# A change to a kernel

A Trainium2 kernel in raw Bass. Each change is traced through the code before it is run; then its result is given, and at the end why.

## The inputs

From the reference program:

~~~python
kernel_name = 'mk_decoder_preln_d2_seqx_r8_3f4345'
~~~

The reference program's inputs, by name, type and shape:

~~~text
x: float32 [8, 256, 128]
ctx_1024: float32 [8, 256, 128]
fside_BxSxS2_0: float32 [8, 256, 256]
L0_attn_W: float32 [768, 128]
L0_attn_b: float32 [768]
L0_attn_Wd: float32 [128, 256]
L0_xattn_Wq: float32 [128, 128]
L0_xattn_bq: float32 [128]
L0_xattn_Wk: float32 [128, 128]
L0_xattn_bk: float32 [128]
L0_xattn_Wv: float32 [128, 128]
L0_xattn_bv: float32 [128]
L0_xattn_Wo: float32 [128, 128]
L0_xattn_bo: float32 [128]
L0_xattn_distance_scaling: float32 []
L0_ffn_router_w: float32 [8, 128]
L0_ffn_w1: float32 [8, 128, 512]
L0_ffn_w2: float32 [8, 512, 128]
L1_attn_Wq: float32 [128, 128]
L1_attn_Wk: float32 [128, 128]
L1_attn_Wv: float32 [128, 128]
L1_attn_Wo: float32 [128, 128]
L1_attn_Wg: float32 [16, 128]
L1_attn_bg: float32 [16]
L1_xattn_ig_kernel: float32 [384, 4]
L1_xattn_ig_bias: float32 [4]
L1_xattn_fg_kernel: float32 [384, 4]
L1_xattn_fg_bias: float32 [4]
L1_xattn_outnorm_weight: float32 [4, 32]
L1_ffn_Wg: float32 [8, 128]
L1_ffn_W1: float32 [8, 128, 512]
L1_ffn_b1: float32 [8, 512]
L1_ffn_W2: float32 [8, 512, 128]
L1_ffn_b2: float32 [8, 128]
~~~

## The kernel

This version passes the check below. Parts that the changes do not touch are left out, as marked.

~~~python
from contextlib import ExitStack
from functools import partial
import numpy as np
import concourse.bass as bass
from concourse import mybir
F32 = mybir.dt.float32
BF16 = mybir.dt.bfloat16
ALU = mybir.AluOpType
ACT = mybir.ActivationFunctionType
AX_X = mybir.AxisListType.X
P = 128
B, S, D = 8, 256, 128
NT = S // P
E0 = 256
EH = E0 // P
H, HD = 16, 8
NE, FF = 8, 512
FC = FF // P
TOPK = 2
CAPACITY = int(1.25 * B * S * TOPK / NE) + 1
MH, MD = 4, 32
PARTS = 3
PAIRS = PARTS * PARTS
GROUP = 32
UNITS = NT * (H // 2)
BIG = 3.0e38
def side_by_side(*lanes):
    at = [[next(g, None), n, g] for n, g in enumerate(lanes)]
    while any(x[0] is not None for x in at):
        x = min((x for x in at if x[0] is not None), key=lambda x: (x[0], x[1]))
        x[0] = next(x[2], None)
def one_by_one(*blocks):
    for b in blocks:
        yield from b
def in_order(steps):
    for place, step in sorted(steps, key=lambda x: x[0]):
        yield place
        step()
def within(block, first, last):
    for place in block:
        yield first + (last - first) * place
class Signal:
    def __init__(self, nc, ctx, name, per, base=0):
        self.sem = ctx.enter_context(nc.semaphore(name))
        self.per = per
        self.base = base
    def at(self, k, n):
        assert n > 0 or self.base > 0, "a wait must be against a value above zero"
        return k * self.per + (self.base + n)
def decoder(nc, a, out):
    with ExitStack() as ctx:
        def sb(name, shape, dt=F32):
            return ctx.enter_context(nc.sbuf_tensor(name, shape, dt))
        def sig(name, per, base=0):
            return Signal(nc, ctx, name, per, base)
        bank = [ctx.enter_context(nc.psum_tensor(f"bank{i}", [P, 512], F32)) for i in range(8)]
# ... lines 57 to 73 left out
        dscale_abs = sb("dscale_abs", [P, 1])
        tiny = sb("tiny", [P, 1])
        w_l = sb("w_l", [P, 4, D])
        wg_l = sb("wg_l", [P, H, HD])
        wg_raw = sb("wg_raw", [P, H])
        bg_l = sb("bg_l", [P, 1])
        w_route = sb("w_route", [P, 2, NE])
        w_up = sb("w_up", [P, 2, NE, FF])
        w_down = sb("w_down", [P, 2, NE, FC, D])
        b_up = sb("b_up", [P, NE * FC])
        b_down = sb("b_down", [NE, D])
        gk_raw = sb("gk_raw", [P, 3, 2 * MH])
        gk = sb("gk", [P, 2, 36])
# ... lines 87 to 89 left out
        x_e0 = sb("x_e0", [P, NT, D])
# ... lines 91 to 148 left out
        gT = scratch(7, S)
# ... lines 150 to 168 left out
        bounce_q = nc.dram_tensor("bounce_q", (2 * PARTS - 1, P, S), BF16, kind="Internal").ap()
        bounce_k = nc.dram_tensor("bounce_k", (PARTS, P, S), BF16, kind="Internal").ap()
        passed_dve = ctx.enter_context(nc.semaphore("passed_dve"))
        passed_pool = ctx.enter_context(nc.semaphore("passed_pool"))
        weights_in = ctx.enter_context(nc.semaphore("weights_in"))
        setup_done = ctx.enter_context(nc.semaphore("setup_done"))
        dve_step = ctx.enter_context(nc.semaphore("dve_step"))
        experts_loaded = ctx.enter_context(nc.semaphore("experts_loaded"))
# ... lines 177 to 180 left out
        front_done = sig("front_done", 1, base=1)
# ... lines 182 to 214 left out
        attn_y = sig("attn_y", 1)
# ... lines 216 to 234 left out
        lin_vg = sig("lin_vg", 2)
# ... lines 236 to 252 left out
        c_ready = sig("c_ready", MH)
        h_psum = sig("h_psum", MH)
        hvar_ready = sig("hvar_ready", 1)
        hrstd_ready = sig("hrstd_ready", 1)
        def unit_at(u):
            return 0.26 + 0.68 * u / UNITS
        OPEN_DOWNS = [4, 7]
        NORM_AT, TURN_AT = [0.035, 0.11], [0.05, 0.13]
        ROUTE_AT, CHOICE_AT, GATE_AT = [0.07, 0.165], [0.10, 0.27], [0.105, 0.28]
        UP_AT = [[0.08, 0.09, 0.11, 0.22, 0.43, 0.44, 0.50, 0.52],
                 [0.17, 0.175, 0.202, 0.204, 0.206, 0.208, 0.22, 0.23]]
        RANK_AT = [0.53, 0.346]
        DOWN_AT = [[0.54, 0.57, 0.75, 0.85, 0.01, 0.07, 0.09, 0.10],
                   [0.388, 0.473, 0.558, 0.643, 0.728, 0.813, 0.958, 0.03]]
        ADD_AT = [[0.543, 0.573, 0.753, 0.853, 0.014, 0.073, 0.093, 0.103],
                  [0.431, 0.516, 0.601, 0.686, 0.771, 0.856, 0.9601, 0.033]]
        def lin_at(i):
            return 0.14 + 0.06 * i
        def head_at(h):
            return 0.70 + 0.05 * h
        def course(eng, front, middle, tail, opening, closing):
            side_by_side(front(0))
            side_by_side(front(1), one_by_one(within(opening(0, 0), -1, 0), closing(0, 0)))
            side_by_side(middle(0), opening(0, 1))
            with eng.Fori(0, B - 2) as k:
                side_by_side(front(k + 2), tail(k), one_by_one(closing(0, k + 1), opening(1, k)))
                side_by_side(middle(k + 1), one_by_one(closing(1, k), opening(0, k + 2)))
            side_by_side(tail(B - 2), closing(0, B - 1))
            side_by_side(middle(B - 1), one_by_one(within(opening(1, B - 2), -0.1, 0.85), within(closing(1, B - 2), 0.85, 0.9)))
            side_by_side(one_by_one(tail(B - 1), opening(1, B - 1), closing(1, B - 1)))
        setup_loads = []
        def setup_load(eng, dst, src):
            setup_loads.append(1)
            eng.dma_start(dst, src).then_inc(weights_in, 16)
        SETUP_OPS = 16
        block = ctx.enter_context(nc.Block())
        @block.sync
        def _(sp):
            for s in (front_done, dist_taken, ctx_taken, x_stored):
                sp.sem_inc(s.sem, s.base)
            def load_front(k):
# ... lines 294 to 309 left out
            def experts_in(l):
                sp.dma_start(w_up[:, l], a["w_up"][l].rearrange("e d f -> d e f")).then_inc(experts_loaded, 16)
                sp.dma_start(w_down[:, l], a["w_down"][l].rearrange("e (c p) d -> p e c d", p=P)).then_inc(experts_loaded, 16)
# ... lines 313 to 328 left out
            def store(k):
                sp.wait_ge(expert_added[1].sem, expert_added[1].at(k, NE))
                sp.dma_start(out[bass.ds(k, 1)].rearrange("o p n d -> p (o n) d"), x_e1[:]).then_inc(x_stored.sem, 16)
# ... lines 332 to 350 left out
        LOADS = len(setup_loads)
        @block.gpsimd
        def _(pool):
            nc.gpsimd.memset(mhalf[:], -0.5).then_inc(setup_done, 1)
            nc.gpsimd.memset(tiny[:], 1e-9).then_inc(setup_done, 1)
            nc.gpsimd.memset(v_pad[:], 0.0).then_inc(setup_done, 1)
            nc.gpsimd.memset(ctx_tok[:, :, :, MD:MD + 1], 1.0).then_inc(setup_done, 1)
            nc.gpsimd.memset(u36[:], 0.0).then_inc(setup_done, 1)
            nc.gpsimd.memset(taken[:], 0.0).then_inc(setup_done, 1)
            pool.wait_ge(setup_done, SETUP_OPS)
            def inverse_root(j, k):
                pool.wait_ge(var_ready[j].sem, var_ready[j].at(k, 1))
                nc.gpsimd.tensor_tensor(norms[j].rstd[:], norms[j].ve[:], mhalf[:, 0:NT], ALU.pow).then_inc(rstd_ready[j].sem, 1)
            def front(k):
                yield 0.0
                inverse_root(0, k)
                yield 0.18
                inverse_root(1, k)
            def opening(l, k):
                yield NORM_AT[l]
                inverse_root(2 if l == 0 else 5, k)
            def closing(l, k):
                yield from ()
            def middle(k):
                yield 0.0
                inverse_root(3, k)
                yield 0.44
                inverse_root(4, k)
                for h in range(MH):
                    yield head_at(h)
                    pool.wait_ge(decay_exp.sem, decay_exp.at(k, h + 1))
                    pool.sem_inc(passed_pool, 1)
                    d = decay[:, h % 2, 0:3:2, :]
                    nc.gpsimd.affine_select(out=d, in_=d, compare_op=ALU.is_ge, fill=0.0, base=0,
                                            pattern=[[0, 2], [1, P]], channel_multiplier=-1).then_inc(decay_cut.sem, 1)
            def tail(k):
                yield 0.02
                pool.wait_ge(hvar_ready.sem, hvar_ready.at(k, 1))
                nc.gpsimd.tensor_tensor(mstat[:, 3], mstat[:, 2], mhalf[:], ALU.pow).then_inc(hrstd_ready.sem, 1)
            course(pool, front, middle, tail, opening, closing)
        @block.scalar
        def _(act):
            act.wait_ge(setup_done, SETUP_OPS)
            def turn_out(j, src, k):
                act.wait_ge(xnT_psum[j].sem, xnT_psum[j].at(k, 1))
                nc.scalar.copy(norms[j].xnT[:], src[:, 0:S]).then_inc(xnT_ready[j].sem, 1)
            def front(k):
                yield 0.0
                act.wait_ge(dist_loaded.sem, dist_loaded.at(k, 16))
                nc.scalar.activation(nb[:], dist[:], ACT.Ln, bias=tiny[:, 0:1]).then_inc(log_dist.sem, 1)
                yield 0.03
                turn_out(0, bank[6], k)
                yield 0.06
                for c in range(3 * EH):
                    act.wait_ge(rnn_proj.sem, rnn_proj.at(k, (c // EH + 1) * EH))
                    nc.scalar.activation((sf, si, sh)[c // EH][:, c % EH], bank[3 + c // EH][:, (c % EH) * S:(c % EH + 1) * S],
                                         ACT.Sigmoid, bias=b_rnn[:, c:c + 1]).then_inc(rnn_sig.sem, 1)
                yield 0.20
                turn_out(1, bank[7], k)
                act.wait_ge(qkv_psum.sem, qkv_psum.at(k, 1))
                nc.scalar.activation(qk_f[:, 0], bank[3][:, 0:S], ACT.Identity, bias=bq_scaled[:, 0:1],
                                     scale=-HD ** -0.5).then_inc(qk_sb.sem, 1)
                act.wait_ge(qkv_psum.sem, qkv_psum.at(k, 2))
                nc.scalar.activation(qk_f[:, 1], bank[4][:, 0:S], ACT.Identity, bias=b_xqk[:, 1:2]).then_inc(qk_sb.sem, 1)
                def turned_copy(u):
                    act.wait_ge(p_turned.sem, p_turned.at(k, u + 1))
                    if u >= 2:
                        act.wait_ge(pv_done.sem, pv_done.at(k, u - 1))
                    nc.scalar.copy(pT[:, u % 2], bank[5 + u % 2][:]).then_inc(pT_odd.sem, 1)
                for u in range(UNITS):
                    yield unit_at(u)
                    act.wait_ge(s_biased.sem, s_biased.at(k, u + 1))
                    if u >= 3:
                        act.wait_ge(p_turned.sem, p_turned.at(k, u - 2))
                    for j in range(2):
                        last = nc.scalar.activation(prob[:, u % 3, j], sc[:, u % 3, j], ACT.Exp, scale=-1.0,
                                                    bias=mneg[:, 2 * u + j:2 * u + j + 1],
                                                    accum_out=esum[:, 2 * u + j:2 * u + j + 1])
                    last.then_inc(p_ready.sem, 1)
                    if u >= 2 and u % 2 == 1:
                        turned_copy(u - 2)
                yield 0.957
                turned_copy(UNITS - 1)
                yield 0.97
                act.wait_ge(pv_done.sem, pv_done.at(k, UNITS))
                nc.scalar.copy(attnT[:], bank[7][:, 0:S]).then_inc(oT_ready.sem, 1)
            def hidden(l, k, e):
                for c2 in range(FC // 2):
                    up = bank[c2][:].rearrange("p (c t) -> p c t", c=2)
                    act.wait_ge(up_psum[l].sem, up_psum[l].at(k, e * FC // 2 + c2 + 1))
                    if l == 0:
                        nc.scalar.activation(hid[:, e, 2 * c2:2 * c2 + 2], up, ACT.Tanh, scale=0.5).then_inc(tanh_ready.sem, 1)
                    else:
                        for c in range(2):
                            f = e * FC + 2 * c2 + c
                            last = nc.scalar.activation(hid[:, e, 2 * c2 + c], up[:, c], ACT.Gelu, bias=b_up[:, f:f + 1])
                        last.then_inc(hid_ready[l].sem, 1)
            def opening(l, k):
                yield TURN_AT[l] + 0.01
                turn_out(2 if l == 0 else 5, bank[0], k)
                def choice():
                    act.wait_ge(route_in[l].sem, route_in[l].at(k, 1))
                    nc.scalar.activation(ex[:], ex[:], ACT.Exp).then_inc(route_exp[l].sem, 1)
                yield from in_order([(CHOICE_AT[l] + 0.001, choice)] + [(UP_AT[l][e], partial(hidden, l, k, e)) for e in range(NE)])
            def closing(l, k):
                yield from ()
            def middle(k):
                yield 0.03
                turn_out(3, bank[7], k)
                yield 0.08
                for i in range(2):
                    act.wait_ge(elu_in.sem, elu_in.at(k, i + 1))
                    nc.scalar.activation(eluv[:, i], tmin[:, i], ACT.Exp).then_inc(elu_exp.sem, 1)
                act.wait_ge(lin_proj.sem, lin_proj.at(k, 3))
                nc.scalar.copy(vT, bank[5][:, 0:S]).then_inc(lin_vg.sem, 1)
                act.wait_ge(lin_proj.sem, lin_proj.at(k, 4))
                nc.scalar.activation(gT, bank[6][:, 0:S], ACT.Sigmoid, bias=bg_l[:, 0:1]).then_inc(lin_vg.sem, 1)
                yield 0.46
                turn_out(4, bank[7], k)
                yield 0.53
                act.wait_ge(fabs_ready.sem, fabs_ready.at(k, 1))
                nc.scalar.activation(fabs, fabs, ACT.Exp, scale=-1.0).then_inc(fexp_ready.sem, 1)
                act.wait_ge(fexp_ready.sem, fexp_ready.at(k, 1))
                nc.scalar.activation(fln, fabs, ACT.Ln, bias=1.0).then_inc(fln_ready.sem, 1)
                yield 0.66
                act.wait_ge(uT_ready.sem, uT_ready.at(k, 1))
                nc.scalar.activation(efm[:], uT[:, :, 32:32 + MH], ACT.Exp, scale=-1.0).then_inc(efm_ready.sem, 1)
                for h in range(MH):
                    yield head_at(h)
                    act.wait_ge(mb_psum.sem, mb_psum.at(k, 2 * (h // 2) + 2))
                    if h >= 2:
                        act.wait_ge(c_ready.sem, c_ready.at(k, h - 1))
                    mb = bank[5 + h // 2][:, (h % 2) * S:(h % 2 + 1) * S]
                    nc.scalar.activation(decay[:, h % 2, 0:2, :], mb.rearrange("p (b t) -> p b t", b=2), ACT.Exp, bias=uT[:, 0, h:h + 1])
                    nc.scalar.activation(decay[:, h % 2, 2, :], mb[:, P:S], ACT.Exp, bias=uT[:, 1, h:h + 1]).then_inc(decay_exp.sem, 1)
            def tail(k):
                yield from ()
            course(act, front, middle, tail, opening, closing)
        @block.tensor
        def _(pe):
            pe.wait_ge(weights_in, 16 * LOADS)
            pe.wait_ge(setup_done, SETUP_OPS)
            def alone():
                pe.wait_ge(setup_done, SETUP_OPS)
            def tok(n):
                return slice(n * P, (n + 1) * P)
            def half(n):
                return slice(n * S, (n + 1) * S)
            def turn(j, dst, k):
                pe.wait_ge(xn_ready[j].sem, xn_ready[j].at(k, 1))
                for n in range(NT):
                    last = nc.tensor.transpose(dst[:, tok(n)], norms[j].xn[:, n], ident[:])
                last.then_inc(xnT_psum[j].sem, 1)
            def front(k):
                yield 0.02
                turn(0, bank[6], k)
# ... lines 507 to 585 left out
                last.then_inc(attn_y.sem, 1)
            def up(l, k, e):
                for c in range(FC):
                    if e >= 1 and c % 2 == 0:
# ... lines 590 to 592 left out
                    if c % 2 == 1:
                        last.then_inc(up_psum[l].sem, 1)
            def down(l, k, e):
                if e >= 1:
                    pe.wait_ge(expert_added[l].sem, expert_added[l].at(k, e))
# ... lines 598 to 601 left out
                pe.wait_ge(hid_ready[l].sem, hid_ready[l].at(k, (e + 1) * FC // 2))
                for n in range(NT):
                    for c in range(FC):
                        last = nc.tensor.matmul(bank[2][:, tok(n)], hid[:, e, c, tok(n)],
                                                w_down[:, l, e, c], start=(c == 0), stop=(c == FC - 1))
                last.then_inc(down_psum[l].sem, 1)
            def opening(l, k):
                j = 2 if l == 0 else 5
                yield TURN_AT[l]
                turn(j, bank[0], k)
                yield ROUTE_AT[l]
                pe.wait_ge(xnT_ready[j].sem, xnT_ready[j].at(k, 1))
                for n in range(NT):
                    last = nc.tensor.matmul(bank[2][:, n * NE:(n + 1) * NE], ne.xnT[:, tok(n)], w_route[:, l], start=True, stop=True)
                last.then_inc(logits_psum[l].sem, 1)
                pe.wait_ge(experts_loaded, 32 * (l + 1))
                def rank():
                    pe.wait_ge(sel_ready.sem, sel_ready.at(k, 1))
                    for n in range(NT):
                        r = bank[2][:, n * NE:(n + 1) * NE]
                        for m in range(n):
                            nc.tensor.matmul(r, ones[:], sel[:, m], start=(m == 0), stop=False)
                        nc.tensor.matmul(r, earlier[:], sel[:, n], start=(n == 0), stop=True)
                    for m in range(NT):
                        last = nc.tensor.matmul(bank[2][:, NT * NE:(NT + 1) * NE], ones[:], sel[:, m],
                                                start=(m == 0), stop=(m == NT - 1))
                    last.then_inc(rank_psum.sem, 1)
                def turn_gates():
                    pe.wait_ge(gate_ready.sem, gate_ready.at(k, 1))
                    for n in range(NT):
                        last = nc.tensor.transpose(bank[2][0:NE, tok(n)], gate[:, n], ident[:])
                    last.then_inc(gateT_psum.sem, 1)
                def bias_of_down():
                    pe.wait_ge(gateT_ready.sem, gateT_ready.at(k, 1))
                    for n in range(NT):
                        last = nc.tensor.matmul(bank[2][:, S + n * P:S + (n + 1) * P], gateT[:, tok(n)], b_down[:], start=True, stop=True)
                    last.then_inc(bias_psum.sem, 1)
                others = [(RANK_AT[l], rank)] if l == 0 else [(RANK_AT[l], turn_gates), (RANK_AT[l] + 0.03, bias_of_down)]
                yield from in_order(others + [(UP_AT[l][e], partial(up, l, k, e)) for e in range(NE)]
                                    + [(DOWN_AT[l][e], partial(down, l, k, e)) for e in range(OPEN_DOWNS[l])])
            def closing(l, k):
                yield from in_order([(DOWN_AT[l][e], partial(down, l, k, e)) for e in range(OPEN_DOWNS[l], NE)])
            def middle(k):
                yield 0.02
                turn(3, bank[7], k)
                yield 0.05
                pe.wait_ge(xnT_ready[3].sem, xnT_ready[3].at(k, 1))
                for i, w in enumerate((w_l[:, 0], w_l[:, 1], w_l[:, 2], wg_l[:].rearrange("p h j -> p (h j)"))):
# ... lines 650 to 671 left out
                pe.wait_ge(phi_ready.sem, phi_ready.at(k, 2))
                pe.wait_ge(lin_vg.sem, lin_vg.at(k, 2))
                spread_k(0)
                spread_q(0)
# ... lines 676 to 722 left out
                weigh_m(MH - 1)
            def tail(k):
                yield from ()
            course(pe, front, middle, tail, opening, closing)
        @block.vector
        def _(dve):
            dve.wait_ge(weights_in, 16 * LOADS)
            nc.vector.tensor_scalar(b_rnn_half[:], b_rnn[:], 0.5, None, ALU.add).then_inc(setup_done, 1)
            nc.vector.tensor_scalar(bq_scaled[:], b_xqk[:, 0:1], -HD ** -0.5, None, ALU.mult).then_inc(setup_done, 1)
            nc.vector.scalar_tensor_tensor(dscale_abs[:], dscale[:], -1.0, dscale[:], ALU.mult, ALU.max).then_inc(setup_done, 1)
            nc.vector.tensor_scalar(w_l[:, 0], w_l[:, 0], HD ** -0.5, None, ALU.mult).then_inc(setup_done, 1)
            nc.vector.tensor_copy(wg_l[:], wg_raw[:].unsqueeze(2).to_broadcast([P, H, HD])).then_inc(setup_done, 1)
            nc.vector.memset(gk[:], 0.0).then_inc(setup_done, 1)
            dve.wait_ge(setup_done, 12)
            for i in range(2):
                g = slice(32 * i, 32 * i + MH)
                r = slice(MH * i, MH * i + MH)
                nc.vector.tensor_copy(gk[:, 0, g], gk_raw[:, 0, r]).then_inc(setup_done, 1)
                nc.vector.tensor_tensor(gk[:, 1, g], gk_raw[:, 1, r], gk_raw[:, 2, r], ALU.add).then_inc(setup_done, 1)
            dve.wait_ge(setup_done, SETUP_OPS)
            class Chain:
                before, here = 0, 0
            LOOP_LINKS = 66
            def link(ins):
                Chain.here += 1
                ins.then_inc(dve_step, 1)
                dve.wait_ge(dve_step, Chain.before + Chain.here)
            def alone():
                dve.sem_inc(passed_dve, 1)
            def layer_norm(j, x, k):
                b = norms[j]
                for n in range(NT):
                    last = nc.vector.bn_stats(b.stats[:, n], x[:, n])
                link(last)
                alone()
                for n in range(NT):
                    last = nc.vector.bn_aggr(b.mv[:, n], b.stats[:, n])
                link(last)
                nc.vector.tensor_scalar(b.ve[:], b.mv[:, :, 1], 1e-5, None, ALU.add).then_inc(var_ready[j].sem, 1)
            def normalised(j, x, k):
                b = norms[j]
                dve.wait_ge(rstd_ready[j].sem, rstd_ready[j].at(k, 1))
                for n in range(NT):
                    last = nc.vector.tensor_scalar(b.xn[:, n], x[:, n], b.mv[:, n, 0:1], b.rstd[:, n:n + 1], ALU.subtract, ALU.mult)
                last.then_inc(xn_ready[j].sem, 1)
            def tiles(b):
                return b[:, 0:S].rearrange("p (n d) -> p n d", n=NT)
            def front(k):
                yield 0.0
                dve.wait_ge(front_loaded.sem, front_loaded.at(k, 32))
# ... lines 773 to 776 left out
                dve.wait_ge(log_dist.sem, log_dist.at(k, 1))
                nc.vector.tensor_scalar(nb[:], nb[:], dscale_abs[:, 0:1], None, ALU.mult).then_inc(dist_taken.sem, 1)
                yield 0.09
                dve.wait_ge(rnn_sig.sem, rnn_sig.at(k, 3 * EH))
# ... lines 781 to 785 left out
                for e in range(EH):
                    nc.vector.tensor_tensor_scan(hT[:, e], sf[:, e], bi[:, e], 0.5, ALU.mult, ALU.add).then_inc(rnn_state.sem, 1)
                yield 0.16
                dve.wait_ge(rnn_y.sem, rnn_y.at(k, 1))
# ... lines 790 to 831 left out
                dve.wait_ge(rspread.sem, rspread.at(k, 1))
                dve.wait_ge(oT_ready.sem, oT_ready.at(k, 1))
                nc.vector.tensor_tensor(attnT[:], attnT[:], bank[4][:, 0:S], ALU.mult).then_inc(attnT_ready.sem, 1)
                yield 0.99
                dve.wait_ge(attn_y.sem, attn_y.at(k, 1))
                nc.vector.tensor_tensor(x_e0[:], tiles(bank[3]), x_in[:], ALU.add).then_inc(front_done.sem, 1)
            def opening(l, k):
                j = 2 if l == 0 else 5
                x = x_e0 if l == 0 else x_e1
                yield NORM_AT[l]
                if l == 0:
                    dve.wait_ge(front_done.sem, front_done.at(k, 1))
                else:
                    dve.wait_ge(ctx_taken.sem, ctx_taken.at(k, 1))
                layer_norm(j, x, k)
                yield NORM_AT[l] + 0.02
                normalised(j, x, k)
                if l == 0:
                    dve.wait_ge(xn_ready[2].sem, xn_ready[2].at(k, 1))
                    link(nc.vector.tensor_tensor(x[:], x[:], ne.xn[:], ALU.add))
                def choose():
                    dve.wait_ge(logits_psum[l].sem, logits_psum[l].at(k, 1))
                    link(nc.vector.tensor_copy(logit[:], bank[2][:, 0:NT * NE].rearrange("p (n e) -> p n e", n=NT)))
# ... lines 855 to 868 left out
                    else:
                        link(r)
                def gates():
                    dve.wait_ge(route_exp[l].sem, route_exp[l].at(k, 1))
                    link(nc.vector.tensor_tensor(ex[:], ex[:], sel[:], ALU.mult))
# ... lines 874 to 878 left out
                    else:
                        link(r)
                def gates_out():
                    dve.wait_ge(gateT_psum.sem, gateT_psum.at(k, 1))
                    nc.vector.tensor_copy(gateT[:], bank[2][0:NE, 0:S]).then_inc(gateT_ready.sem, 1)
                def add_bias():
                    dve.wait_ge(bias_psum.sem, bias_psum.at(k, 1))
                    nc.vector.tensor_tensor(x[:], bank[2][:, S:2 * S].rearrange("p (n d) -> p n d", n=NT), x[:], ALU.add
                                            ).then_inc(bias_added.sem, 1)
                    dve.wait_ge(bias_added.sem, bias_added.at(k, 1))
                def keep():
                    dve.wait_ge(rank_psum.sem, rank_psum.at(k, 1))
                    ranks = bank[2][:, 0:NT * NE].rearrange("p (n e) -> p n e", n=NT)
                    link(nc.vector.tensor_tensor(cnt[:], ranks, taken[:].unsqueeze(1).to_broadcast([P, NT, NE]), ALU.add))
                    nc.vector.tensor_tensor(taken[:], bank[2][:, NT * NE:(NT + 1) * NE], taken[:], ALU.add).then_inc(rank_read.sem, 1)
                    link(nc.vector.tensor_scalar(cnt[:], cnt[:], CAPACITY - 0.5, 0.5, ALU.is_lt, ALU.mult))
                    link(nc.vector.tensor_tensor(gate[:], gate[:], cnt[:], ALU.mult))
                def silu(e):
                    for c2 in range(FC // 2):
                        dve.wait_ge(tanh_ready.sem, tanh_ready.at(k, e * FC // 2 + c2 + 1))
                        h = hid[:, e, 2 * c2:2 * c2 + 2]
                        nc.vector.scalar_tensor_tensor(h, h, 1.0, bank[c2][:].rearrange("p (c t) -> p c t", c=2),
                                                       ALU.add, ALU.mult).then_inc(hid_ready[0].sem, 1)
                steps = [(CHOICE_AT[l], choose), (GATE_AT[l], gates)]
                if l == 0:
                    steps += [(RANK_AT[l] + 0.01, keep)] + [(UP_AT[l][e] + 0.004, partial(silu, e)) for e in range(NE)]
                else:
                    steps += [(RANK_AT[l] + 0.01, gates_out), (RANK_AT[l] + 0.035, add_bias)]
                yield from in_order(steps + [(ADD_AT[l][e], partial(add_expert, l, k, e)) for e in range(OPEN_DOWNS[l])])
            def add_expert(l, k, e):
                x = x_e0 if l == 0 else x_e1
                dve.wait_ge(down_psum[l].sem, down_psum[l].at(k, e + 1))
                if e >= 1:
                    dve.wait_ge(expert_added[l].sem, expert_added[l].at(k, e))
                to = x_mid if l == 0 and e == NE - 1 else x
                for n in range(NT):
                    last = nc.vector.scalar_tensor_tensor(to[:, n], bank[2][:, n * P:(n + 1) * P],
                                                          gate[:, n, e:e + 1], x[:, n], ALU.mult, ALU.add)
                last.then_inc(expert_added[l].sem, 1)
            def closing(l, k):
                yield from in_order([(ADD_AT[l][e], partial(add_expert, l, k, e)) for e in range(OPEN_DOWNS[l], NE)])
            def middle(k):
                yield 0.0
                dve.wait_ge(expert_added[0].sem, expert_added[0].at(k, NE))
                layer_norm(3, x_mid, k)
                yield 0.015
                normalised(3, x_mid, k)
                yield 0.07
                for i in range(2):
                    dve.wait_ge(lin_proj.sem, lin_proj.at(k, i + 1))
                    nc.vector.tensor_scalar(tmin[:, i], bank[3 + i][:, 0:S], 0.0, None, ALU.min).then_inc(elu_in.sem, 1)
                yield 0.09
                for i in range(2):
                    dve.wait_ge(elu_exp.sem, elu_exp.at(k, i + 1))
                    nc.vector.scalar_tensor_tensor(phi[:, i], bank[3 + i][:, 0:S], 0.0, eluv[:, i], ALU.max, ALU.add).then_inc(phi_ready.sem, 1)
                dve.wait_ge(lin_vg.sem, lin_vg.at(k, 2))
                for i in range(HD // 2):
                    yield lin_at(i)
                    dve.wait_ge(kb_psum.sem, kb_psum.at(k, i + 1))
                    nc.vector.tensor_tensor(kv[:, i % 2], bank[3 + i % 2][:].rearrange("p (r t) -> p r t", r=2),
                                            vT.unsqueeze(1).to_broadcast([P, 2, S]), ALU.mult).then_inc(kv_ready.sem, 1)
                    dve.wait_ge(kv_ready.sem, kv_ready.at(k, i + 1))
                    for r in range(2):
                        last = nc.vector.tensor_tensor_scan(st[:, i % 2, r], gT, kv[:, i % 2, r], 0.0, ALU.mult, ALU.add)
                    link(last)
                    dve.wait_ge(qb_psum.sem, qb_psum.at(k, i + 1))
                    if i >= 2:
                        dve.wait_ge(lin_fold.sem, lin_fold.at(k, i - 1))
                    nc.vector.tensor_tensor(qs[:, i % 2], bank[5 + i % 2][:].rearrange("p (r t) -> p r t", r=2), st[:, i % 2],
                                            ALU.mult).then_inc(qs_ready.sem, 1)
                yield 0.42
                dve.wait_ge(lin_fold.sem, lin_fold.at(k, HD // 2))
                link(nc.vector.tensor_tensor(x_lin[:], tiles(bank[7]), x_mid[:], ALU.add))
                layer_norm(4, x_lin, k)
                yield 0.445
                normalised(4, x_lin, k)
                yield 0.50
                dve.wait_ge(gates_psum.sem, gates_psum.at(k, 1))
                link(nc.vector.tensor_scalar(fsum, bank[3][32:32 + MH, 0:S], gbias[32:32 + MH, 0:1], None, ALU.add))
                nc.vector.scalar_tensor_tensor(fabs, fsum, -1.0, fsum, ALU.mult, ALU.max).then_inc(fabs_ready.sem, 1)
                nc.vector.tensor_scalar(fmin, fsum, 0.0, None, ALU.min)
                link(nc.vector.tensor_scalar(ig, bank[3][0:MH, 0:S], gbias[0:MH, 0:1], None, ALU.add))
                yield 0.55
                dve.wait_ge(fln_ready.sem, fln_ready.at(k, 1))
                link(nc.vector.tensor_tensor_scan(fcum, fmin, fln, 0.0, ALU.add, ALU.subtract))
                link(nc.vector.tensor_tensor(u36[0:MH, :], ig, fcum, ALU.subtract))
                link(nc.vector.tensor_tensor_scan(umax, u36[0:MH, :], u36[0:MH, :], -BIG, ALU.max, ALU.max))
                nc.vector.tensor_scalar(mrow, umax, -1.0, None, ALU.mult)
                nc.vector.tensor_tensor(u36[32:32 + MH, :], fcum, umax, ALU.add).then_inc(m_ready.sem, 1)
                yield 0.63
                dve.wait_ge(uT_psum.sem, uT_psum.at(k, 1))
                nc.vector.tensor_copy(uT[:], bank[7][:, 0:NT * 36].rearrange("p (n g) -> p n g", n=NT)).then_inc(uT_ready.sem, 1)
                for h in range(MH):
                    yield head_at(h)
                    dve.wait_ge(qk_psum.sem, qk_psum.at(k, h + 1))
                    dve.wait_ge(decay_cut.sem, decay_cut.at(k, h + 1))
                    if h >= 2:
                        dve.wait_ge(h_psum.sem, h_psum.at(k, h - 1))
                    nc.vector.scalar_tensor_tensor(cT[:, h % 2], bank[3 + h % 2][:, 0:3 * P].rearrange("p (b t) -> p b t", b=3), MD ** -0.5,
                                                   decay[:, h % 2], ALU.mult, ALU.mult).then_inc(c_ready.sem, 1)
            def tail(k):
                yield 0.01
                dve.wait_ge(h_psum.sem, h_psum.at(k, MH))
                dve.wait_ge(efm_ready.sem, efm_ready.at(k, 1))
                NG = NT * MH
                hb = bank[7][:, 0:NG * (MD + 1)].rearrange("p (g d) -> p g d", d=MD + 1)
                nrm_g = nrm[:].rearrange("p n h -> p (n h)")
                rn_g = rn[:].rearrange("p n h -> p (n h)")
                def per_head(v):
                    return v.unsqueeze(2).to_broadcast([P, NG, MD])
                link(nc.vector.tensor_copy(nrm_g, hb[:, :, MD]))
                link(nc.vector.scalar_tensor_tensor(nrm[:], nrm[:], -1.0, nrm[:], ALU.mult, ALU.max))
                link(nc.vector.tensor_tensor(nrm[:], nrm[:], efm[:], ALU.max))
                link(nc.vector.tensor_scalar(nrm[:], nrm[:], 1e-6, None, ALU.add))
                link(nc.vector.reciprocal(rn[:], nrm[:]))
                link(nc.vector.tensor_tensor(hh, hb[:, :, 0:MD], per_head(rn_g), ALU.mult))
                link(nc.vector.tensor_reduce(mstat[:, 0], hh, AX_X, ALU.add))
                link(nc.vector.tensor_scalar(mstat[:, 0], mstat[:, 0], 1.0 / MD, None, ALU.mult))
                link(nc.vector.tensor_tensor(hc, hh, per_head(mstat[:, 0]), ALU.subtract))
                link(nc.vector.tensor_tensor(hsq, hc, hc, ALU.mult))
                link(nc.vector.tensor_reduce(mstat[:, 1], hsq, AX_X, ALU.add))
                nc.vector.tensor_scalar(mstat[:, 2], mstat[:, 1], 1.0 / MD, 1e-6, ALU.mult, ALU.add).then_inc(hvar_ready.sem, 1)
                yield 0.065
                dve.wait_ge(hrstd_ready.sem, hrstd_ready.at(k, 1))
                link(nc.vector.tensor_tensor(hn, hc, per_head(mstat[:, 3]), ALU.mult))
                hn_t = hn.rearrange("p (n h) d -> p n (h d)", n=NT)
                link(nc.vector.tensor_tensor(hn_t, hn_t, onw[:].unsqueeze(1).to_broadcast([P, NT, D]), ALU.mult))
                dve.wait_ge(x_stored.sem, x_stored.at(k, 0))
                nc.vector.tensor_tensor(x_e1[:], hn_t, x_lin[:], ALU.add).then_inc(ctx_taken.sem, 1)
            side_by_side(front(0))
            side_by_side(front(1), one_by_one(within(opening(0, 0), -1, 0), closing(0, 0)))
            side_by_side(middle(0), opening(0, 1))
            first = Chain.here
            with dve.Fori(0, B - 2) as k:
                Chain.before, Chain.here = k * LOOP_LINKS + first, 0
                side_by_side(front(k + 2), tail(k), one_by_one(closing(0, k + 1), opening(1, k)))
                side_by_side(middle(k + 1), one_by_one(closing(1, k), opening(0, k + 2)))
                assert Chain.here == LOOP_LINKS, f"LOOP_LINKS is {Chain.here}"
            Chain.before, Chain.here = first + (B - 2) * LOOP_LINKS, 0
            side_by_side(tail(B - 2), closing(0, B - 1))
            side_by_side(middle(B - 1), one_by_one(within(opening(1, B - 2), -0.1, 0.85), within(closing(1, B - 2), 0.85, 0.9)))
            side_by_side(one_by_one(tail(B - 1), opening(1, B - 1), closing(1, B - 1)))
def _layout(inp):
    def put(v):
        return np.ascontiguousarray(v)
    i = {k: np.asarray(v) for k, v in inp.items()}
    def tokens(v):
        return put(v.reshape(B, NT, P, v.shape[-1]).transpose(0, 2, 1, 3))
    def by_feature(v):
        return v.reshape(H, HD, -1).swapaxes(0, 1).reshape(v.shape)
    eye = np.eye(P, dtype=np.float32)
    pick = np.zeros((H, HD, HD, H, HD), np.float32)
    for h in range(H):
        for k in range(HD):
            pick[h, k, k, h, :] = 1
    of_head = np.repeat(np.eye(H, dtype=np.float32), HD, axis=1)
    row = np.zeros((MH, MH, P), np.float32)
    for h in range(MH):
        row[h, h] = 1
    r = {
        "x": tokens(i["x"]),
        "dist": tokens(i["fside_BxSxS2_0"]),
        "ctx": tokens(i["ctx_1024"]),
        "ctxT": put(i["ctx_1024"].transpose(0, 2, 1)),
        "ident": eye,
        "earlier": np.triu(np.ones((P, P), np.float32), 1),
        "ones": np.ones((P, P), np.float32),
        "lower": put(np.broadcast_to(np.tril(np.ones((NE, NE), np.float32), -1), (P, NE, NE))),
        "pick": pick.reshape(P, HD, P),
        "row": row,
        "of_head": of_head,
        "w_rnn": put(i["L0_attn_W"].T),
        "b_rnn": put(i["L0_attn_b"].reshape(3 * EH, P).T),
        "wd_rnn": put(i["L0_attn_Wd"].T.reshape(E0 // P, P, D).transpose(1, 0, 2)),
        "w_x": put(np.stack([(by_feature(i[f"L0_xattn_W{k}"]) if k in "qk" else i[f"L0_xattn_W{k}"]).T for k in "qkvo"], 1)),
        "b_xqk": put(np.stack([by_feature(i["L0_xattn_bq"]), by_feature(i["L0_xattn_bk"])], 1)),
        "bv": i["L0_xattn_bv"], "bo": i["L0_xattn_bo"],
        "dscale": i["L0_xattn_distance_scaling"].reshape(1),
        "w_l": put(np.stack([i[f"L1_attn_W{k}"].T for k in "qkvo"], 1)),
        "wg_l": put(i["L1_attn_Wg"].T),
        "bg_l": put(np.broadcast_to(i["L1_attn_bg"].reshape(H, 1), (H, HD)).reshape(P, 1)),
        "w_route": put(np.stack([i["L0_ffn_router_w"].T, i["L1_ffn_Wg"].T], 1)),
        "w_up": put(np.stack([i["L0_ffn_w1"], i["L1_ffn_W1"]])),
        "w_down": put(np.stack([i["L0_ffn_w2"], i["L1_ffn_W2"]])),
        "b_up": put(i["L1_ffn_b1"].reshape(NE * FC, P).T),
        "b_down": i["L1_ffn_b2"],
        "gk_raw": put(np.concatenate([i["L1_xattn_ig_kernel"].reshape(3, P, MH),
                                      i["L1_xattn_fg_kernel"].reshape(3, P, MH)], 2).transpose(1, 0, 2)),
        "gate_bias": put(np.stack([i["L1_xattn_ig_bias"], i["L1_xattn_fg_bias"]]).reshape(2, MH, 1)),
        "onw": put(i["L1_xattn_outnorm_weight"].reshape(D)),
    }
    return r
def kernel(**inputs):
# ... lines 1072 to 1075 left out
    aps = {k[3:]: nc.dram_tensor(k, v.shape, mybir.dt.from_np(v.dtype), kind="ExternalInput").ap()
           for k, v in arrays.items()}
    out = nc.dram_tensor("out_x", (B, P, NT, D), F32, kind="ExternalOutput").ap()
# ... lines 1079 to 1083 left out
~~~

## The check

Each version is built for the chip and then run in the instruction-level simulator with its race detector on. The run must end, and the outputs must be finite and agree with the reference within bounds. A version can fail by a data race, a semaphore race, a deadlock, NaN or inf, wrong values, a read of memory that it has not written, or a refusal by the build. The simulator fills memory that was never written with NaN and refuses most reads of bytes that still belong to an earlier tile.

## Change 1, to the kernel above

~~~diff
--- before.py
+++ after.py
@@ -77,6 +77,7 @@
         wg_l = sb("wg_l", [P, H, HD])
         wg_raw = sb("wg_raw", [P, H])
         bg_l = sb("bg_l", [P, 1])
+        bg_half = sb("bg_half", [P, 1])
         w_route = sb("w_route", [P, 2, NE])
         w_up = sb("w_up", [P, 2, NE, FF])
         w_down = sb("w_down", [P, 2, NE, FC, D])
@@ -256,35 +257,43 @@
         hrstd_ready = sig("hrstd_ready", 1)
         def unit_at(u):
             return 0.26 + 0.68 * u / UNITS
-        OPEN_DOWNS = [4, 7]
-        NORM_AT, TURN_AT = [0.035, 0.11], [0.05, 0.13]
-        ROUTE_AT, CHOICE_AT, GATE_AT = [0.07, 0.165], [0.10, 0.27], [0.105, 0.28]
+        OPEN_DOWNS = [4, 7, 8]
+        TAIL_AT = [0.016, 0.066]
         UP_AT = [[0.08, 0.09, 0.11, 0.22, 0.43, 0.44, 0.50, 0.52],
-                 [0.17, 0.175, 0.202, 0.204, 0.206, 0.208, 0.22, 0.23]]
-        RANK_AT = [0.53, 0.346]
+                 [0.17, 0.175, 0.202, 0.204, 0.206, 0.208, 0.22, 0.23],
+                 [0.20, 0.22, 0.30, 0.40, 0.50, 0.60, 0.70, 0.80]]
+        RANK_AT = [0.53, 0.346, 0.26]
         DOWN_AT = [[0.54, 0.57, 0.75, 0.85, 0.01, 0.07, 0.09, 0.10],
-                   [0.388, 0.473, 0.558, 0.643, 0.728, 0.813, 0.958, 0.03]]
+                   [0.388, 0.473, 0.558, 0.643, 0.728, 0.813, 0.958, 0.03],
+                   [0.35, 0.45, 0.55, 0.65, 0.75, 0.85, 0.90, 0.95]]
         ADD_AT = [[0.543, 0.573, 0.753, 0.853, 0.014, 0.073, 0.093, 0.103],
-                  [0.431, 0.516, 0.601, 0.686, 0.771, 0.856, 0.9601, 0.033]]
+                  [0.431, 0.516, 0.601, 0.686, 0.771, 0.856, 0.9601, 0.033],
+                  [0.37, 0.47, 0.57, 0.67, 0.77, 0.87, 0.92, 0.97]]
+        NORM_AT = [0.035, 0.11, 0.0]
+        TURN_AT = [0.05, 0.13, 0.05]
+        ROUTE_AT = [0.07, 0.165, 0.10]
+        CHOICE_AT = [0.10, 0.27, 0.15]
+        GATE_AT = [0.105, 0.28, 0.18]
         def lin_at(i):
             return 0.14 + 0.06 * i
         def head_at(h):
             return 0.70 + 0.05 * h
         def course(eng, front, middle, tail, opening, closing):
             side_by_side(front(0))
-            side_by_side(front(1), one_by_one(within(opening(0, 0), -1, 0), closing(0, 0)))
+            side_by_side(front(1), opening(0, 0, 1))
+            side_by_side(closing(0, 0, 1))
             side_by_side(middle(0), opening(0, 1))
             with eng.Fori(0, B - 2) as k:
                 side_by_side(front(k + 2), tail(k), one_by_one(closing(0, k + 1), opening(1, k)))
                 side_by_side(middle(k + 1), one_by_one(closing(1, k), opening(0, k + 2)))
             side_by_side(tail(B - 2), closing(0, B - 1))
             side_by_side(middle(B - 1), one_by_one(within(opening(1, B - 2), -0.1, 0.85), within(closing(1, B - 2), 0.85, 0.9)))
-            side_by_side(one_by_one(tail(B - 1), opening(1, B - 1), closing(1, B - 1)))
+            side_by_side(one_by_one(tail(B - 1), opening(1, B - 1, 2)))
         setup_loads = []
         def setup_load(eng, dst, src):
             setup_loads.append(1)
             eng.dma_start(dst, src).then_inc(weights_in, 16)
-        SETUP_OPS = 16
+        SETUP_OPS = 17
         block = ctx.enter_context(nc.Block())
         @block.sync
         def _(sp):
@@ -366,10 +375,12 @@
                 inverse_root(0, k)
                 yield 0.18
                 inverse_root(1, k)
-            def opening(l, k):
-                yield NORM_AT[l]
+            def opening(l, k, t=None):
+                t = l if t is None else t
+                yield NORM_AT[t]
                 inverse_root(2 if l == 0 else 5, k)
-            def closing(l, k):
+            def closing(l, k, t=None):
+                t = l if t is None else t
                 yield from ()
             def middle(k):
                 yield 0.0
@@ -384,7 +395,7 @@
                     nc.gpsimd.affine_select(out=d, in_=d, compare_op=ALU.is_ge, fill=0.0, base=0,
                                             pattern=[[0, 2], [1, P]], channel_multiplier=-1).then_inc(decay_cut.sem, 1)
             def tail(k):
-                yield 0.02
+                yield TAIL_AT[0] + 0.01
                 pool.wait_ge(hvar_ready.sem, hvar_ready.at(k, 1))
                 nc.gpsimd.tensor_tensor(mstat[:, 3], mstat[:, 2], mhalf[:], ALU.pow).then_inc(hrstd_ready.sem, 1)
             course(pool, front, middle, tail, opening, closing)
@@ -445,14 +456,16 @@
                             f = e * FC + 2 * c2 + c
                             last = nc.scalar.activation(hid[:, e, 2 * c2 + c], up[:, c], ACT.Gelu, bias=b_up[:, f:f + 1])
                         last.then_inc(hid_ready[l].sem, 1)
-            def opening(l, k):
-                yield TURN_AT[l] + 0.01
+            def opening(l, k, t=None):
+                t = l if t is None else t
+                yield TURN_AT[t] + 0.01
                 turn_out(2 if l == 0 else 5, bank[0], k)
                 def choice():
                     act.wait_ge(route_in[l].sem, route_in[l].at(k, 1))
                     nc.scalar.activation(ex[:], ex[:], ACT.Exp).then_inc(route_exp[l].sem, 1)
-                yield from in_order([(CHOICE_AT[l] + 0.001, choice)] + [(UP_AT[l][e], partial(hidden, l, k, e)) for e in range(NE)])
-            def closing(l, k):
+                yield from in_order([(CHOICE_AT[t] + 0.001, choice)] + [(UP_AT[t][e], partial(hidden, l, k, e)) for e in range(NE)])
+            def closing(l, k, t=None):
+                t = l if t is None else t
                 yield from ()
             def middle(k):
                 yield 0.03
@@ -464,7 +477,7 @@
                 act.wait_ge(lin_proj.sem, lin_proj.at(k, 3))
                 nc.scalar.copy(vT, bank[5][:, 0:S]).then_inc(lin_vg.sem, 1)
                 act.wait_ge(lin_proj.sem, lin_proj.at(k, 4))
-                nc.scalar.activation(gT, bank[6][:, 0:S], ACT.Sigmoid, bias=bg_l[:, 0:1]).then_inc(lin_vg.sem, 1)
+                nc.scalar.activation(gT, bank[6][:, 0:S], ACT.Tanh, bias=bg_half[:, 0:1], scale=0.5).then_inc(lin_vg.sem, 1)
                 yield 0.46
                 turn_out(4, bank[7], k)
                 yield 0.53
@@ -605,11 +618,12 @@
                         last = nc.tensor.matmul(bank[2][:, tok(n)], hid[:, e, c, tok(n)],
                                                 w_down[:, l, e, c], start=(c == 0), stop=(c == FC - 1))
                 last.then_inc(down_psum[l].sem, 1)
-            def opening(l, k):
+            def opening(l, k, t=None):
+                t = l if t is None else t
                 j = 2 if l == 0 else 5
-                yield TURN_AT[l]
+                yield TURN_AT[t]
                 turn(j, bank[0], k)
-                yield ROUTE_AT[l]
+                yield ROUTE_AT[t]
                 pe.wait_ge(xnT_ready[j].sem, xnT_ready[j].at(k, 1))
                 for n in range(NT):
                     last = nc.tensor.matmul(bank[2][:, n * NE:(n + 1) * NE], ne.xnT[:, tok(n)], w_route[:, l], start=True, stop=True)
@@ -636,11 +650,12 @@
                     for n in range(NT):
                         last = nc.tensor.matmul(bank[2][:, S + n * P:S + (n + 1) * P], gateT[:, tok(n)], b_down[:], start=True, stop=True)
                     last.then_inc(bias_psum.sem, 1)
-                others = [(RANK_AT[l], rank)] if l == 0 else [(RANK_AT[l], turn_gates), (RANK_AT[l] + 0.03, bias_of_down)]
-                yield from in_order(others + [(UP_AT[l][e], partial(up, l, k, e)) for e in range(NE)]
-                                    + [(DOWN_AT[l][e], partial(down, l, k, e)) for e in range(OPEN_DOWNS[l])])
-            def closing(l, k):
-                yield from in_order([(DOWN_AT[l][e], partial(down, l, k, e)) for e in range(OPEN_DOWNS[l], NE)])
+                others = [(RANK_AT[t], rank)] if l == 0 else [(RANK_AT[t], turn_gates), (RANK_AT[t] + 0.03, bias_of_down)]
+                yield from in_order(others + [(UP_AT[t][e], partial(up, l, k, e)) for e in range(NE)]
+                                    + [(DOWN_AT[t][e], partial(down, l, k, e)) for e in range(OPEN_DOWNS[t])])
+            def closing(l, k, t=None):
+                t = l if t is None else t
+                yield from in_order([(DOWN_AT[t][e], partial(down, l, k, e)) for e in range(OPEN_DOWNS[t], NE)])
             def middle(k):
                 yield 0.02
                 turn(3, bank[7], k)
@@ -733,7 +748,8 @@
             nc.vector.tensor_scalar(w_l[:, 0], w_l[:, 0], HD ** -0.5, None, ALU.mult).then_inc(setup_done, 1)
             nc.vector.tensor_copy(wg_l[:], wg_raw[:].unsqueeze(2).to_broadcast([P, H, HD])).then_inc(setup_done, 1)
             nc.vector.memset(gk[:], 0.0).then_inc(setup_done, 1)
-            dve.wait_ge(setup_done, 12)
+            nc.vector.tensor_scalar(bg_half[:], bg_l[:], 0.5, None, ALU.mult).then_inc(setup_done, 1)
+            dve.wait_ge(setup_done, 13)
             for i in range(2):
                 g = slice(32 * i, 32 * i + MH)
                 r = slice(MH * i, MH * i + MH)
@@ -742,7 +758,7 @@
             dve.wait_ge(setup_done, SETUP_OPS)
             class Chain:
                 before, here = 0, 0
-            LOOP_LINKS = 66
+            LOOP_LINKS = 67
             def link(ins):
                 Chain.here += 1
                 ins.then_inc(dve_step, 1)
@@ -835,16 +851,17 @@
                 yield 0.99
                 dve.wait_ge(attn_y.sem, attn_y.at(k, 1))
                 nc.vector.tensor_tensor(x_e0[:], tiles(bank[3]), x_in[:], ALU.add).then_inc(front_done.sem, 1)
-            def opening(l, k):
+            def opening(l, k, t=None):
+                t = l if t is None else t
                 j = 2 if l == 0 else 5
                 x = x_e0 if l == 0 else x_e1
-                yield NORM_AT[l]
+                yield NORM_AT[t]
                 if l == 0:
                     dve.wait_ge(front_done.sem, front_done.at(k, 1))
                 else:
                     dve.wait_ge(ctx_taken.sem, ctx_taken.at(k, 1))
                 layer_norm(j, x, k)
-                yield NORM_AT[l] + 0.02
+                yield NORM_AT[t] + 0.02
                 normalised(j, x, k)
                 if l == 0:
                     dve.wait_ge(xn_ready[2].sem, xn_ready[2].at(k, 1))
@@ -899,12 +916,12 @@
                         h = hid[:, e, 2 * c2:2 * c2 + 2]
                         nc.vector.scalar_tensor_tensor(h, h, 1.0, bank[c2][:].rearrange("p (c t) -> p c t", c=2),
                                                        ALU.add, ALU.mult).then_inc(hid_ready[0].sem, 1)
-                steps = [(CHOICE_AT[l], choose), (GATE_AT[l], gates)]
+                steps = [(CHOICE_AT[t], choose), (GATE_AT[t], gates)]
                 if l == 0:
-                    steps += [(RANK_AT[l] + 0.01, keep)] + [(UP_AT[l][e] + 0.004, partial(silu, e)) for e in range(NE)]
+                    steps += [(RANK_AT[t] + 0.01, keep)] + [(UP_AT[t][e] + 0.004, partial(silu, e)) for e in range(NE)]
                 else:
-                    steps += [(RANK_AT[l] + 0.01, gates_out), (RANK_AT[l] + 0.035, add_bias)]
-                yield from in_order(steps + [(ADD_AT[l][e], partial(add_expert, l, k, e)) for e in range(OPEN_DOWNS[l])])
+                    steps += [(RANK_AT[t] + 0.01, gates_out), (RANK_AT[t] + 0.035, add_bias)]
+                yield from in_order(steps + [(ADD_AT[t][e], partial(add_expert, l, k, e)) for e in range(OPEN_DOWNS[t])])
             def add_expert(l, k, e):
                 x = x_e0 if l == 0 else x_e1
                 dve.wait_ge(down_psum[l].sem, down_psum[l].at(k, e + 1))
@@ -915,8 +932,9 @@
                     last = nc.vector.scalar_tensor_tensor(to[:, n], bank[2][:, n * P:(n + 1) * P],
                                                           gate[:, n, e:e + 1], x[:, n], ALU.mult, ALU.add)
                 last.then_inc(expert_added[l].sem, 1)
-            def closing(l, k):
-                yield from in_order([(ADD_AT[l][e], partial(add_expert, l, k, e)) for e in range(OPEN_DOWNS[l], NE)])
+            def closing(l, k, t=None):
+                t = l if t is None else t
+                yield from in_order([(ADD_AT[t][e], partial(add_expert, l, k, e)) for e in range(OPEN_DOWNS[t], NE)])
             def middle(k):
                 yield 0.0
                 dve.wait_ge(expert_added[0].sem, expert_added[0].at(k, NE))
@@ -932,6 +950,7 @@
                     dve.wait_ge(elu_exp.sem, elu_exp.at(k, i + 1))
                     nc.vector.scalar_tensor_tensor(phi[:, i], bank[3 + i][:, 0:S], 0.0, eluv[:, i], ALU.max, ALU.add).then_inc(phi_ready.sem, 1)
                 dve.wait_ge(lin_vg.sem, lin_vg.at(k, 2))
+                link(nc.vector.tensor_scalar(gT, gT, 0.5, 0.5, ALU.mult, ALU.add))
                 for i in range(HD // 2):
                     yield lin_at(i)
                     dve.wait_ge(kb_psum.sem, kb_psum.at(k, i + 1))
@@ -977,7 +996,7 @@
                     nc.vector.scalar_tensor_tensor(cT[:, h % 2], bank[3 + h % 2][:, 0:3 * P].rearrange("p (b t) -> p b t", b=3), MD ** -0.5,
                                                    decay[:, h % 2], ALU.mult, ALU.mult).then_inc(c_ready.sem, 1)
             def tail(k):
-                yield 0.01
+                yield TAIL_AT[0]
                 dve.wait_ge(h_psum.sem, h_psum.at(k, MH))
                 dve.wait_ge(efm_ready.sem, efm_ready.at(k, 1))
                 NG = NT * MH
@@ -998,7 +1017,7 @@
                 link(nc.vector.tensor_tensor(hsq, hc, hc, ALU.mult))
                 link(nc.vector.tensor_reduce(mstat[:, 1], hsq, AX_X, ALU.add))
                 nc.vector.tensor_scalar(mstat[:, 2], mstat[:, 1], 1.0 / MD, 1e-6, ALU.mult, ALU.add).then_inc(hvar_ready.sem, 1)
-                yield 0.065
+                yield TAIL_AT[1]
                 dve.wait_ge(hrstd_ready.sem, hrstd_ready.at(k, 1))
                 link(nc.vector.tensor_tensor(hn, hc, per_head(mstat[:, 3]), ALU.mult))
                 hn_t = hn.rearrange("p (n h) d -> p n (h d)", n=NT)
@@ -1006,7 +1025,8 @@
                 dve.wait_ge(x_stored.sem, x_stored.at(k, 0))
                 nc.vector.tensor_tensor(x_e1[:], hn_t, x_lin[:], ALU.add).then_inc(ctx_taken.sem, 1)
             side_by_side(front(0))
-            side_by_side(front(1), one_by_one(within(opening(0, 0), -1, 0), closing(0, 0)))
+            side_by_side(front(1), opening(0, 0, 1))
+            side_by_side(closing(0, 0, 1))
             side_by_side(middle(0), opening(0, 1))
             first = Chain.here
             with dve.Fori(0, B - 2) as k:
@@ -1017,7 +1037,7 @@
             Chain.before, Chain.here = first + (B - 2) * LOOP_LINKS, 0
             side_by_side(tail(B - 2), closing(0, B - 1))
             side_by_side(middle(B - 1), one_by_one(within(opening(1, B - 2), -0.1, 0.85), within(closing(1, B - 2), 0.85, 0.9)))
-            side_by_side(one_by_one(tail(B - 1), opening(1, B - 1), closing(1, B - 1)))
+            side_by_side(one_by_one(tail(B - 1), opening(1, B - 1, 2)))
 def _layout(inp):
     def put(v):
         return np.ascontiguousarray(v)
~~~

### Trace

**Step 1. The diff in order.**
- A new SBUF tensor `bg_half` [P, 1] adds 4 bytes per partition.
- The place tables gain a third column. Entries 0 and 1 of every table keep their numbers. `OPEN_DOWNS` becomes [4, 7, 8].
- `course` and its DVE copy: the prologue `within(opening(0, 0), -1, 0), closing(0, 0)` beside `front(1)` becomes `side_by_side(front(1), opening(0, 0, 1))` and then `side_by_side(closing(0, 0, 1))`. The last line uses `opening(1, B - 1, 2)` with no closing.
- `SETUP_OPS` goes from 16 to 17, the DVE wait from 12 to 13.
- `opening` and `closing` on four engines take `t`, which indexes the tables.
- Tail places: DVE 0.01 to 0.016 and 0.065 to 0.066, Pool 0.02 to 0.026.
- ACT writes `gT` with Tanh, bias `bg_half`, scale 0.5. DVE then rescales `gT` through a `link`, and `LOOP_LINKS` goes from 66 to 67.

**Step 2. Setup counts.** Pool issues 6 increments of `setup_done`. DVE issues b_rnn_half, bq_scaled, dscale_abs, w_l, wg_l, gk and bg_half, which is 7. The sum is 13, so `dve.wait_ge(setup_done, 13)` needs all of them. The loop over i adds 4, giving 17. `bg_half` reads `bg_l` after `weights_in` has reached 16 * LOADS, and ACT waits for 17 before any use. This closes.

**Step 3. The gate.** Is the sigmoid preserved? tanh(0.5 z + 0.5 b) * 0.5 + 0.5 equals sigmoid(z + b), and `bg_half` is 0.5 b. DVE waits `lin_vg` for 2, so ACT's writes of vT and `gT` are complete. The rescale runs in place with equal input and output patterns, and `link` waits for it before `tensor_tensor_scan(... gT ...)`. The `link` stands outside `for i`, so each `middle` adds exactly one, and each Fori trip has one `middle`: 66 + 1 = 67. `Chain.before` for trip k is first + 67k, which matches. The operands are SBUF tensors and immediates. This closes.

**Step 4. The tail places.** In a loop trip DVE now runs `add_expert(0, k+1, 4)` at 0.014 before the tail at 0.016. PE's down for e=4 is at 0.01 and needs `expert_added` from e=3, issued in the preceding `middle` group at 0.853. Does the Pool move cause a cycle? Pool waits `hvar_ready`, produced by DVE from 0.016, and DVE waits for `hrstd_ready` only at 0.066. Pool's next printed step is `inverse_root(2 or 5)` at 0.11 and front's at 0.18. No cycle appears in the printed lines.

**Step 5. The final group.** `opening(1, 7, 2)` performs all 8 downs and adds. The tail comes first by `one_by_one`. PE places up(0) 0.20, up(1) 0.22, gates 0.26, bias 0.29, up(2) 0.30, down(0) 0.35; every up(e) precedes down(e), ending with up(7) 0.80 and down(7) 0.95. DVE has choose 0.15, gates 0.18, gates_out 0.27, add_bias 0.295, first add 0.37. ACT has choice 0.151. Each consumer follows its producer, and `expert_added[1]` reaches at(7, 8), which `store` waits for. This closes.

**Step 6. Prologue, order of the opening.** For l=0, t=1, DVE has norm 0.11, normalised 0.13, silu(0) 0.174 up to silu(7) 0.234, choose 0.27, gates 0.28, keep 0.356, adds for e=0..6 at 0.431 to 0.9601. PE has turn 0.13, route 0.165, ups 0.17 to 0.23, rank 0.346, downs 0.388 to 0.958. ACT has turn_out 0.14, hidden 0.17 to 0.23, choice 0.271. Can this hang against `front(1)`? ACT's step at 0.20 waits for `qkv_psum` 2 before hidden(2) at 0.202, and silu(2) is at 0.206 on DVE. The places of the QKV matmuls on PE, the bank-reuse waits in `up`, and DVE's front steps between 0.16 and 0.26 are left out. The loop's `opening(1, k)` places the same ups beside a front, but has no silu on DVE. A hang is not shown and not fully excluded.

**Step 7. Prologue, the life of `x_e0`.** Does x_e0 survive until sequence 0 has used it last? `add_expert(0, 0, 7)` computes `to = x_mid` from `x[:, n]`, with x = `x_e0`. Since OPEN_DOWNS[1] is 7, expert 7 is left to `closing(0, 0, 1)`, which is a separate `side_by_side` after the whole of `front(1)`. But `front(1)` contains, at 0.99:
`nc.vector.tensor_tensor(x_e0[:], tiles(bank[3]), x_in[:], ALU.add).then_inc(front_done.sem, 1)`.
So the DVE issue order is adds 0..6 into `x_e0` (last at 0.9601), the overwrite with sequence 1's front result (0.99), then expert 7's add reading `x_e0`. Before the change the closing adds stood at 0.014, 0.073, 0.093 and 0.103, ahead of 0.99. Now x_mid of sequence 0 becomes sequence 1's x_e0 plus one expert term, which loses the residual and experts 0 to 6. This holds on every schedule in which the program order is kept.

**Step 8. Is that read ordered after the write?** Between them DVE waits only `down_psum[0].at(0, 8)` = 8 and `expert_added[0].at(0, 7)` = 7. The front write increments `front_done` to 1 + 2 = 3. `down(0, 0, 7)` on PE waits for `expert_added` 7 and `hid_ready` 16, plus nothing visible on `front_done`; for e >= 1 the printed wait is the expert one. Lines 598 to 601 are left out. The first DVE wait for `front_done.at(1, 1)` is in `opening(0, 1)`, in the next group. The Trainium skill's Vector engine page states that the DRAIN does not make a same-engine read-after-write safe, and that a semaphore or an intervening op is what removes staleness; nothing is issued on DVE between the 0.99 write and expert 7's first add. So an unordered read-after-write on SBUF `x_e0` stands on the page.

**Step 9. The write before it.** Is the 0.99 overwrite ordered after `add_expert(0, 0, 6)`, which reads and writes `x_e0` at 0.9601? The visible waits between are `rspread`, `oT_ready` and `attn_y`; `expert_added` 7 is waited for only by down(7) and by expert 7's add, in the closing. PE's down(6) needs only count 6. This write-after-write pair also lacks a visible completion wait, though other DVE instructions stand between. Step 8 is the stronger case.

**Step 10. Rest of the prologue.** `opening(0, 1)` after it waits for `front_done` 3 and reads `x_e0`, which expert 7 did not write, so sequence 1 itself is sound. Its adds start at 0.543, after the closing. Banks 0 to 2 stay with the opening, and the front's printed banks are 3 to 7.

**Step 11. Weighing.** The setup, the gate and the final group close. The prologue moves expert 7's read of `x_e0` behind the write of the next sequence. That gives wrong values for sequence 0 at the end, and, sooner, two unordered accesses to `x_e0` on DVE at the end of the `front(1)` group, which the race detector is expected to meet before any output is compared. A hang in unseen front places is a smaller possibility. The forecast is a data race.

Verdict before the run: it fails with a data race (chance of passing: 4 in 100).

### Result

The version failed with a data race.

~~~text
RaceCondition: Single-core race (core 0)
READ(x_e0) without proper synchronization with prior op WRITE(x_e0) which is DVE instruction #272, but this READ is only synchronized with DVE instructions through #271.
Prior Instruction I-3598 : DVE TensorTensor wait:S[attn_y]>=2 out=[dt.float32@x_e0_set:[[256, 128], [1, 256]]] in=[dt.float32@bank3_set:[[512, 128], [1, 256]], dt.float32@x_in_set:[[256, 128], [1, 256]]] op=AluOpType.add  update:S[front_done]++1
Current Instruction I-3601 : DVE TensorScalarPtr wait:S[expert_added0]>=7 out=[dt.float32@x_mid_set:[[256, 128], [1, 128]]] in=[dt.float32@bank2_set:[[512, 128], [1, 128]], dt.float32@gate_set+7:[[16, 128], [1, 1]], dt.float32@x_e0_set:[[256, 128], [1, 128]]] op0=AluOpType.mult reverse0=False op1=AluOpType.add reverse1=False apply_transpose=False is_tensor_scalar_addr=False is_scalar_tensor_tensor=True is_tensor_tensor_scan=False negate_second_output=False 
~~~

## Trying a fix

Steps 7 and 8: READ I-3601 (expert_added0>=7, output x_mid) is expert 7's add; WRITE I-3598 (attn_y>=2, DVE instruction #272) is the 0.99 step. Moving expert 7 ahead of 0.99 in both course copies restores value and order; a wait alone would keep wrong data.

~~~diff
--- before.py
+++ after.py
@@ -281,6 +281,5 @@
         def course(eng, front, middle, tail, opening, closing):
             side_by_side(front(0))
-            side_by_side(front(1), opening(0, 0, 1))
-            side_by_side(closing(0, 0, 1))
+            side_by_side(front(1), one_by_one(opening(0, 0, 1), within(closing(0, 0, 1), 0.961, 0.965)))
             side_by_side(middle(0), opening(0, 1))
             with eng.Fori(0, B - 2) as k:
@@ -1026,6 +1025,5 @@
                 nc.vector.tensor_tensor(x_e1[:], hn_t, x_lin[:], ALU.add).then_inc(ctx_taken.sem, 1)
             side_by_side(front(0))
-            side_by_side(front(1), opening(0, 0, 1))
-            side_by_side(closing(0, 0, 1))
+            side_by_side(front(1), one_by_one(opening(0, 0, 1), within(closing(0, 0, 1), 0.961, 0.965)))
             side_by_side(middle(0), opening(0, 1))
             first = Chain.here
~~~

Expert 7's down lands at 0.96112 and its add at 0.961132, after add 6 at 0.9601 and before the 0.99 write, so x_mid gets sequence 0's residual. No semaphore or link count changes. The failed run already passed I-3598, which speaks against a hang earlier in that DVE stream. Risks are a left-out PE or DVE step near 0.961 that crosses the pair, and a later fault in the loop or final group that the race hid. Chance of passing: 84 in 100.

The patched version passed the check.

The check passes with expert 7's down and add issued before the 0.99 write; the patched version was not run on a chip. The patch cures the fault. It gives up the separate closing group after `front(1)` and squeezes that down and add, whose table places are 0.03 and 0.033, into 0.961 to 0.965. That no left-out step crosses the pair rested on unprinted lines; the run bears it out only as a whole.

## Why change 1 failed

The rule is the message's: a read on the same engine still needs a completion wait or an explicit drain that covers the earlier write. Before the change, the whole opening stood below place 0 and the closing adds ended at 0.103, so the last read of the old `x_e0` came ahead of the overwrite.

A chip would be harmed. Even in strict order, sequence 0's `x_mid` would be built from sequence 1's front result, by the code (not run).

The trace in hindsight. Steps 7 and 8 decided it, and both hold. Step 9's suspicion rested on left-out lines: the message raises no objection at I-3598. The likely cover is the chain from the `attnT` multiply through `attnT_ready` to `attn_y`; the PE wait is not printed. The patched version places one more add before 0.99, at 0.961132, and passes. Step 6's doubt about a hang beside `front(1)` is settled for the simulator: the patched version keeps the same up places beside it and ends. Step 7's wrong values follow from the code but were not run to a comparison.

To carry over. When a change moves work between interleaved groups, check for each buffer that the last read of the old contents still comes before the overwrite, and that every pair of accesses to the same bytes whose order the move has changed, one of them a write, is still ordered by a completion wait or an explicit drain, on DVE, ACT and Pool within the same engine too.
